# A change to a kernel

A Trainium2 kernel in raw Bass. Each change is traced through the code before it is run; then its result is given, and at the end why.

## The inputs

From the reference program:

~~~python
kernel_name = 'mk_decoder_postln_d2_seqx_r8_d598a5'
~~~

The reference program's inputs, by name, type and shape:

~~~text
x: float32 [32, 128, 128]
ctx_1024: float32 [32, 128, 128]
L0_attn_Wq: float32 [128, 128]
L0_attn_bq: float32 [128]
L0_attn_Wk: float32 [128, 128]
L0_attn_bk: float32 [128]
L0_attn_Wv: float32 [128, 128]
L0_attn_bv: float32 [128]
L0_attn_Wo: float32 [128, 128]
L0_attn_bo: float32 [128]
L0_attn_dist_scale: float32 []
L0_attn_W1: float32 [128, 512]
L0_attn_b1: float32 [512]
L0_attn_W2: float32 [512, 128]
L0_attn_b2: float32 [128]
L0_attn_ln1_g: float32 [128]
L0_attn_ln1_b: float32 [128]
L0_attn_ln2_g: float32 [128]
L0_attn_ln2_b: float32 [128]
L0_xattn_Wq: float32 [128, 128]
L0_xattn_bq: float32 [128]
L0_xattn_Wk: float32 [128, 128]
L0_xattn_bk: float32 [128]
L0_xattn_Wv: float32 [128, 128]
L0_xattn_bv: float32 [128]
L0_xattn_Wo: float32 [128, 128]
L0_xattn_bo: float32 [128]
L0_ffn_Wg: float32 [8, 128]
L0_ffn_W1: float32 [8, 256, 128]
L0_ffn_b1: float32 [8, 256]
L0_ffn_W2: float32 [8, 256, 128]
L0_ffn_b2: float32 [8, 256]
L0_ffn_W3: float32 [8, 128, 256]
L0_ffn_b3: float32 [8, 128]
L1_attn_w_qkv: float32 [128, 384]
L1_attn_w_proj: float32 [128, 128]
L1_attn_b_proj: float32 [128]
L1_xattn_Wi: float32 [128, 128]
L1_xattn_bi: float32 [128]
L1_xattn_Wg: float32 [128, 128]
L1_xattn_bg: float32 [128]
L1_xattn_A: float32 [128, 128]
L1_xattn_Bm: float32 [128, 128]
L1_xattn_Wo: float32 [128, 128]
L1_xattn_bo: float32 [128]
L1_xattn_decay: float32 [1, 16, 1]
L1_ffn_switch_w: float32 [128, 8]
L1_ffn_switch_b: float32 [8]
L1_ffn_w1: float32 [8, 128, 512]
L1_ffn_b1: float32 [8, 512]
L1_ffn_w2: float32 [8, 512, 128]
L1_ffn_b2: float32 [8, 128]
~~~

## The kernel

This version passes the check below. Parts that the changes do not touch are left out, as marked.

~~~python
from contextlib import ExitStack
import numpy as np
import concourse.bass as bass
from concourse import mybir
F32 = mybir.dt.float32
BF16 = mybir.dt.bfloat16
I32 = mybir.dt.int32
U32 = mybir.dt.uint32
ACT = mybir.ActivationFunctionType
ALU = mybir.AluOpType
AX = mybir.AxisListType
P = 128
BATCH = 32
SLOTS = 4
TURNS = BATCH // SLOTS
# ... lines 16 to 23 left out
EXPERTS = 8
# ... lines 25 to 27 left out
REGION = TOKENS + P
# ... lines 29 to 35 left out
        self.eng, self.sem, self.turn, self.per_turn, self.count = eng, sem, turn, per_turn, 0
    def mark(self, ins):
        ins.then_inc(self.sem, 1)
        self.count += 1
        return self.sem, self.turn * self.per_turn + self.count
# ... lines 41 to 44 left out
LEAD = 8
def give_leads(eng, ctx):
    for sem in ctx.led:
# ... lines 48 to 53 left out
    def sem(self, name, lead=0):
        self.sems.append(self.nc.alloc_semaphore(name))
        if lead:
            self.led.append(self.sems[-1])
        return self.sems[-1]
# ... lines 59 to 61 left out
def stand_alone(eng, c):
    eng.sem_inc(c["stood"], 1)
# ... lines 64 to 67 left out
def repeat(ap, n):
    return ap.unsqueeze(1).to_broadcast([ap.shape[0], n, ap.shape[1]])
# ... lines 70 to 78 left out
ROWS = tuple((n, P) for n in ("a_bv", "a_bo", "a_b2", "ln1_g", "ln1_b", "ln2_g", "ln2_b", "x_bv", "x_bo", "l_bo")) + (
    ("iota8", EXPERTS), ("row_base", EXPERTS), ("gate1_b", EXPERTS), ("iota_tiles", TILES0), ("ds_col", 1))
PARTS = 4
def load_constants(nc, ctx, d):
    c = dict()
    loads = []
    def sb(name, shape, dt=F32):
        return ctx.enter_context(nc.sbuf_tensor("c_" + name, shape, dt))
    def packed(name, members):
        tile, at = sb(name, [P, sum(n for _, n in members)]), 0
# ... lines 89 to 96 left out
    rows, n = packed("rows", ROWS)
# ... lines 98 to 147 left out
def norm_buffers(nc, ctx, tag, c):
    def sb(name, shape):
        return ctx.enter_context(nc.sbuf_tensor(f"{tag}_{name}", shape, F32))
# ... lines 151 to 153 left out
def dve_norm_begin(nc, dve, n, chain, src, src_step, gain=None):
    steps = list(src_step)
    for s in range(SLOTS):
        chain.wait(steps[s])
        steps[s] = chain.mark(nc.vector.bn_stats(n["stats"][s][:], src[s]))
# ... lines 159 to 161 left out
        steps[s] = chain.mark(nc.vector.bn_aggr(n["mv"][:, s, :], n["stats"][s][:]))
# ... lines 163 to 169 left out
def dve_norm_end(nc, dve, n, chain, index, src, steps, dst, offset=None, free=None, done=None):
    steps = list(steps)
    dve.wait_ge(n["rstd_ready"], index + 1)
    for s in range(SLOTS):
        if free:
            free(s)
        if offset:
            chain.wait(steps[s])
# ... lines 178 to 182 left out
        if done is None:
            steps[s] = chain.mark(ins)
        else:
            ins.then_inc(done[0], 1)
            steps[s] = done[0], done[2] + done[1] * SLOTS + (s + 1)
    return steps
def dve_norm(nc, dve, n, chain, index, src, src_step, dst, affine=None, free=None, done=None):
    gain, offset = affine or (None, None)
    steps = dve_norm_begin(nc, dve, n, chain, src, src_step, gain)
    return dve_norm_end(nc, dve, n, chain, index, src, steps, dst, offset, free, done)
def pool_norm(nc, pool, n, c, index):
    pool.wait_ge(n["var_ready"], index + 1)
    nc.gpsimd.tensor_tensor(n["rstd"][:], n["ve"][:], c["minus_half"][:], ALU.pow).then_inc(n["rstd_ready"], 1)
def banks(nc, ctx, tag):
    def by_slot(name):
        return [ctx.enter_context(nc.psum_tensor(f"{tag}_bank_{name}{s}", [P, 512], F32)) for s in range(SLOTS)]
    return dict(x=by_slot("x"), y=by_slot("y"))
LOGITS, COUNTS = 2, 3
def route_buffers(nc, ctx, tag, picks):
    def sb(name, shape, dt=F32):
        return ctx.enter_context(nc.sbuf_tensor(f"{tag}_{name}", shape, dt))
    def sem(name, lead=0):
        return ctx.sem(f"{tag}_{name}", lead)
    return dict(picks=picks, logits=sb("logits", [P, SLOTS, EXPERTS]), top=sb("top", [P, SLOTS, 8]),
                at=sb("at", [P, SLOTS, 8], U32), at_f=sb("at_f", [P, SLOTS, 8]),
# ... lines 208 to 214 stand in the diff
                scattered=[sem(f"scattered{s}") for s in range(SLOTS)], rows_free=sem("rows_free", LEAD))
def pe_logits(nc, pe, r, bank, xT, gate):
    for s in range(SLOTS):
        last = nc.tensor.matmul(bank[LOGITS][:, s * EXPERTS:(s + 1) * EXPERTS], lhsT=xT[s], rhs=gate[:],
                                start=True, stop=True)
    last.then_inc(r["logits_done"], 1)
def pe_count(nc, pe, r, c, bank, turn):
    pe.wait_ge(r["hot_ready"], turn + 1)
    for s in range(SLOTS + 1):
        out = bank[COUNTS][:, s * EXPERTS:(s + 1) * EXPERTS]
        for before in range(s):
            last = nc.tensor.matmul(out, lhsT=c["ones"][:], rhs=r["any"][:, before, :], start=before == 0,
                                    stop=s == SLOTS and before == s - 1)
        if s < SLOTS:
            nc.tensor.matmul(out, lhsT=c["tri"][:], rhs=r["any"][:, s, :], start=s == 0, stop=True)
    last.then_inc(r["counted"], 1)
def dve_route(nc, dve, r, c, chain, turn, bank, gate_bias, kept):
    picks, taken = r["picks"], kept["taken"]
    wide = [P, SLOTS, EXPERTS]
    def of_turn(big, q):
        return big[:, bass.ds(turn * SLOTS, SLOTS), q:q + 1].rearrange("p n o -> p (n o)")
    dve.wait_ge(r["logits_done"], turn + 1)
    logits = bank[LOGITS][:, 0:SLOTS * EXPERTS].rearrange("p (s e) -> p s e", e=EXPERTS)
    if gate_bias is None:
        step = chain.mark(nc.vector.tensor_copy(r["logits"][:], logits))
    else:
        step = chain.mark(nc.vector.tensor_tensor(r["logits"][:], logits, repeat(gate_bias[:], SLOTS), ALU.add))
    chain.wait(step)
    stand_alone(dve, c)
    steps = [chain.mark(nc.vector.max(r["top"][:, s, :], r["logits"][:, s, :])) for s in range(SLOTS)]
    for s in range(SLOTS):
        chain.wait(steps[s])
        stand_alone(dve, c)
        step = chain.mark(nc.vector.max_index(r["at"][:, s, :], r["top"][:, s, :], r["logits"][:, s, :]))
    nc.vector.tensor_tensor(r["gap"][:], (r["logits"] if picks == 1 else r["top"])[:],
                            r["top"][:, :, 0:1].to_broadcast(wide), ALU.subtract).then_inc(r["gap_ready"], 1)
# ... lines 251 to 253 left out
        step = chain.mark(nc.vector.tensor_tensor(r["hot"][q][:], repeat(c["iota8"][:], SLOTS),
                                                  r["at_f"][:, :, q:q + 1].to_broadcast(wide), ALU.is_equal))
    chain.wait(step)
    if picks == 2:
        nc.vector.tensor_tensor(r["any"][:], r["hot"][0][:], r["hot"][1][:], ALU.add).then_inc(r["hot_ready"], 1)
# ... lines 259 to 262 left out
        step = chain.mark(nc.vector.reduce_sum(r["den"][:], r["ex"][:], AX.X))
    else:
        step = chain.mark(nc.vector.tensor_scalar_add(r["den"][:], r["ex"][:, :, 1], 1.0))
# ... lines 266 to 268 left out
    nc.vector.tensor_copy(of_turn(kept["weights"], 0), r["den"][:])
    if picks == 2:
        nc.vector.tensor_tensor(of_turn(kept["weights"], 1), r["den"][:], r["ex"][:, :, 1], ALU.mult)
    dve.wait_ge(r["counted"], turn + 1)
    counts = bank[COUNTS][:, 0:(SLOTS + 1) * EXPERTS].rearrange("p (s e) -> p s e", e=EXPERTS)
    step = chain.mark(nc.vector.tensor_tensor(r["place"][:], counts[:, 0:SLOTS, :], repeat(taken[:], SLOTS), ALU.add))
    chain.wait(step)
    after = chain.mark(nc.vector.tensor_tensor(taken[:], counts[:, SLOTS, :], taken[:], ALU.add))
    steps = [chain.mark(nc.vector.tensor_tensor(r["put"][q][:], r["hot"][q][:], r["place"][:], ALU.mult))
# ... lines 278 to 280 left out
        step = chain.mark(nc.vector.reduce_sum(of_turn(kept["rows"], q), r["put"][q][:], AX.X))
# ... lines 282 to 284 left out
    nc.vector.tensor_copy(r["row_u"][:], kept["rows"][:, bass.ds(turn * SLOTS, SLOTS), :]).then_inc(r["rows_ready"], 1)
    chain.wait(after)
def act_route(nc, act, r, turn):
    act.wait_ge(r["gap_ready"], turn + 1)
    nc.scalar.activation(r["ex"][:], r["gap"][:], ACT.Exp).then_inc(r["ex_ready"], 1)
# ... lines 290 to 296 left out
def pool_scattered(pool, r, turn):
    for s in range(SLOTS):
        pool.wait_ge(r["scattered"][s], (turn + 1) * (16 * r["picks"]))
        pool.sem_inc(r["rows_free"], 1)
def table_buffers(nc, ctx, kept, tag):
    def sb(name, shape, dt=F32):
        return ctx.enter_context(nc.sbuf_tensor(f"{tag}_{name}", shape, dt))
# ... lines 304 to 315 left out
def write_pads(eng, pad, t, sorted_rows, half):
    eng.wait_ge(t["free_ready"], 1)
    rows = load_registers(eng, t["name"], t["free"][0:1, half * SLOTS:(half + 1) * SLOTS], EXPERTS * REGION - P)
# ... lines 319 to 322 left out
def dve_table(nc, dve, c, kept, t, returned=True):
# ... lines 324 to 335 left out
    step(nc.vector.tensor_tensor(need_f[:], kept["taken"][:], c["row_base"][:], ALU.subtract))
# ... lines 337 to 348 left out
    step(nc.vector.tensor_tensor(weighed[:], past[:], repeat(need[:], tiles), ALU.mult))
    step(nc.vector.reduce_sum(first[:], weighed[:], AX.X))
    step(nc.vector.tensor_tensor(tile[:], tile[:], first[:], ALU.subtract))
    step(nc.vector.tensor_scalar_mul(row[:], expert[:], float(REGION)))
    step(nc.vector.scalar_tensor_tensor(out=row[:], in0=tile[:], scalar=float(P), in1=row[:],
                                        op0=ALU.mult, op1=ALU.add))
# ... lines 355 to 361 left out
    step(nc.vector.scalar_tensor_tensor(out=shift[:], in0=shift[:], scalar=float(P), in1=c["row_base"][:],
                                        op0=ALU.mult, op1=ALU.subtract))
    nc.vector.tensor_copy(jump[:, 0:1], shift[:, 0:1])
    step(nc.vector.tensor_tensor(jump[:, 1:EXPERTS], shift[:, 1:EXPERTS], shift[:, 0:EXPERTS - 1], ALU.subtract))
    rows = kept["rows"][:, 0:BATCH, :].rearrange("p n k -> p (n k)")
    step(nc.vector.tensor_tensor(over[:], bcast(rows, EXPERTS), repeat(c["row_base"][:], n_rows), ALU.is_ge))
    step(nc.vector.tensor_tensor(over[:], over[:], repeat(jump[:], n_rows), ALU.mult))
    step(nc.vector.reduce_sum(moved[:], over[:], AX.X))
    step(nc.vector.tensor_tensor(out_f[:], moved[:], rows, ALU.add))
    nc.vector.memset(kept["weights"][:, BATCH:, :], 0.0)
    nc.vector.memset(kept["out_rows"][:, BATCH:, :], 0)
    step(nc.vector.tensor_copy(kept["out_rows"][:, 0:BATCH, :].rearrange("p n k -> p (n k)"), out_f[:]))
def ring(nc, ctx, name, shape, n, dt=F32):
    return [ctx.enter_context(nc.sbuf_tensor(f"{name}_{k}", shape, dt)) for k in range(n)]
SHIFT = 4
FRAME = 2 * G
# ... lines 378 to 386 stand in the diff
    return (place // G, n, place % G) if 0 <= n < BATCH else None
ENCODE_TICKS = range(-11, FRAME * (BATCH + SHIFT) + 64)
UNIT_NUMBER = {tick: k for k, tick in enumerate(t for t in ENCODE_TICKS if unit_at(t))}
# ... lines 390 to 397 left out
LATE = 4
VEC_TURNS = turns([("bias", 0)] + [use for tick in ENCODE_TICKS for use in (
    ("back0", at(tick, 6)), ("qk_wo1", frame_at(tick, -8, 48)), ("wo0_w2", frame_at(tick, 10, 18)), ("back1", at(tick, 43)),
    ("logits", group_at(tick, 61)), ("counts", group_at(tick, 69))) if use[1] is not None])
ACT_TURNS = turns([("bias", 0)] + [use for tick in ENCODE_TICKS for use in (
    ("mix0_v0", frame_at(tick, 8, -8)), ("x2_x3", at(tick, 27, BATCH + LATE)), ("q1v1", at(tick, 28)),
    ("x_x1_mix1", frame_at(tick, -11, 13, 45)), ("hidden", at(tick, 14))) if use[1] is not None])
def phase_encode(nc, c, d, scr, keep, experts0):
    with Phase(nc) as ctx:
        def sem(name, lead=0):
            return ctx.sem("e_" + name, lead)
        def tiles(name, shape, n=2):
            return ring(nc, ctx, "e_" + name, shape, n)
        def bank(name):
            return ctx.enter_context(nc.psum_tensor(f"e_bank_{name}", [P, 512], F32))
# ... lines 413 to 415 left out
        kept = keep["route0"]
# ... lines 417 to 427 left out
        x2, x3, xT23 = tiles("x2", [P, P]), tiles("x3", [P, P], 10), tiles("x2T_x3T", [P, 2, P], 7)
# ... lines 429 to 434 left out
        vec_written, vec_read, act_written, act_read = sem("vec_written"), sem("vec_read"), sem("act_written"), sem("act_read")
# ... lines 436 to 447 left out
        def _(sp):
            give_leads(sp, ctx)
            def load(n):
                if n >= 4:
                    sp.wait_ge(act_written, ACT_TURNS["x_x1_mix1", n - 6] + 1)
# ... lines 453 to 457 left out
            sp.wait_ge(act_written, ACT_TURNS["x_x1_mix1", -2] + 1)
            load_experts(sp, keep, experts0, d, ("m_wgv", "m_wd", "m_bgv", "m_bd"))
            for tick in ENCODE_TICKS:
                if (n := at(tick, -8)) is not None:
                    sp.wait_ge(act_read, ACT_TURNS["x_x1_mix1", n - 2] + 1)
                    sp.dma_start(dram_tile(scr["ctxT"], n), xc[n % 6][:, P:2 * P]).then_inc(ctx_saved[n % 6], 16)
                    if n + 4 < BATCH:
                        load(n + 4)
                if (n := at(tick, 56)) is not None:
                    sp.wait_ge(x3_ready, n + 1)
                    sp.dma_start(dram_tile(scr["x3"], n), x3[n % 10][:]).then_inc(x3_saved[n % 10], 16)
            write_pads(sp, c["zeros"], table, scr["sorted0"], 0)
# ... lines 470 to 475 left out
        def _(pool):
            def power(kind, n):
                slot = 2 * kind + n % 2
                pool.wait_ge(var_ready[kind], n + 1)
                nc.gpsimd.tensor_tensor(rstd[slot][:], ve[slot][:], c["minus_half"][:, 0:1], ALU.pow).then_inc(rstd_ready[kind], 1)
# ... lines 481 to 486 stand in the diff
                if (n := at(tick, 20)) is not None:
                    power(1, n)
                if (n := at(tick, 51)) is not None:
# ... lines 490 to 492 left out
                if (n := at(tick, -8)) is not None:
                    pool.wait_ge(x_loaded[n % 4], (n // 4) * 32 + 32)
                    if n == 0:
                        pool.wait_ge(vec_read, 1)
                    if n >= 4:
                        pool.wait_ge(vec_read, VEC_TURNS["wo0_w2", n - 3] + 1)
# ... lines 499 to 502 left out
                if (n := at(tick, -6)) is not None:
                    pool.wait_ge(vec_read, VEC_TURNS["qk_wo1", n - 1] + 1)
# ... lines 505 to 507 left out
                if (n := at(tick, 26)) is not None:
                    pool.wait_ge(x2_ready, n + 1)
                    if n >= 4:
                        pool.wait_ge(vec_read, VEC_TURNS["qk_wo1", n + 2] + 1)
                    nc.gpsimd.tensor_tensor(x2_bo[n % 4][:], x2[n % 2][:], bo[:, 1, :], ALU.add).then_inc(x2_bo_ready, 1)
                if (n := at(tick, 13)) is not None:
                    pool.wait_ge(x1_ready, n + 1)
                    if n >= 3:
                        pool.wait_ge(vec_read, VEC_TURNS["wo0_w2", n - 1] + 1)
                    nc.gpsimd.tensor_tensor(x1_b2[n % 3][:], x1[n % 2][:], c["a_b2"][:], ALU.add).then_inc(x1_b2_ready, 1)
                if (n := at(tick, 29)) is not None:
                    if n >= 2:
# ... lines 520 to 536 stand in the diff
                pe.wait_ge(probs_ready, k + 1)
                if k:
                    pe.wait_ge(probs_t_ready, k)
                for j in range(G):
                    last = nc.tensor.transpose(turned_bank[:, j * P:(j + 1) * P], pr[k % 3][:, j, :], c["ident"][:])
                last.then_inc(probs_turned, 1)
            def weigh(att, n, g, k):
                pe.wait_ge(probs_t_ready, k + 1)
                if g == 0:
                    pe.wait_ge(act_read, (ACT_TURNS["q1v1", n] if att else ACT_TURNS["mix0_v0", n - 1]) + 1)
# ... lines 547 to 557 left out
            def window(k, g):
                bank_free(k - G + g)
                nc.tensor.matmul(quad[:, g, :], lhsT=c["ident_bf"][:], rhs=repeat(c["window_bf"][:], G), start=True, stop=False)
# ... lines 561 to 564 left out
            def scores(att, n, k):
                if att:
                    pe.wait_ge(k1_ready, n + 1)
                    pe.wait_ge(act_read, ACT_TURNS["q1v1", n] + 1)
# ... lines 569 to 571 left out
                for g in range(G):
                    rows = slice(32 * g, 32 * g + 32)
# ... lines 574 to 583 left out
            for tick in ENCODE_TICKS:
                place = tick % FRAME
# ... lines 586 to 640 left out
                if (n := at(tick, 6)) is not None:
                    pe.wait_ge(mix_copied, UNIT_NUMBER[8 * n] // G + 1)
                    pe.wait_ge(vec_read, VEC_TURNS["back0", n])
# ... lines 644 to 649 left out
                if (n := at(tick, 43)) is not None:
                    pe.wait_ge(mix_copied, UNIT_NUMBER[8 * n + 36] // G + 1)
                    pe.wait_ge(vec_read, VEC_TURNS["back1", n])
# ... lines 653 to 655 left out
                if (n := at(tick, 28)) is not None:
                    pe.wait_ge(act_read, ACT_TURNS["q1v1", n])
                    nc.tensor.matmul(act_bank[:, 0:P], lhsT=c["x_wq"][:], rhs=xT23[n % 7][:, 0, :], start=True, stop=True)
                    nc.tensor.matmul(act_bank[:, P:2 * P], lhsT=xc[n % 6][:, P:2 * P], rhs=c["x_wv"][:], start=True, stop=True)\
                        .then_inc(act_written, 1)
                if (f := frame_at(tick, -11, 13, 45)) is not None:
                    pe.wait_ge(act_read, ACT_TURNS["x_x1_mix1", f])
# ... lines 663 to 669 left out
                    if (n := at(tick, 45)) is not None:
                        pe.wait_ge(vec_read, VEC_TURNS["back1", n] + 1)
                        last = nc.tensor.transpose(act_bank[:, 3 * P:4 * P], mix[1][:], c["ident"][:])
                    last.then_inc(act_written, 1)
                if (n := at(tick, 14)) is not None:
                    pe.wait_ge(act_read, ACT_TURNS["hidden", n])
                    for k in range(FF1 // P):
# ... lines 677 to 698 stand in the diff
        def _(act):
            def read(name, n):
                act.wait_ge(act_written, ACT_TURNS[name, n] + 1)
            read("bias", 0)
            nc.scalar.activation(bvT[:].rearrange("p a t -> p (a t)"), act_bank[:, 0:2 * P], ACT.Copy).then_inc(act_read, 1)
            act.wait_ge(buffers_set, 2)
            for tick in ENCODE_TICKS:
# ... lines 706 to 721 left out
                if (f := frame_at(tick, 9, -7)) is not None:
                    read("mix0_v0", f)
# ... lines 724 to 728 left out
                    last.then_inc(act_read, 1)
                if (n := at(tick, 27, BATCH + LATE)) is not None:
                    read("x2_x3", n)
                    both = slice(0 if n < BATCH else 1, 2 if n >= LATE else 1)
                    nc.scalar.activation(xT23[n % 7][:, both, :], act_bank[:, 0:2 * P].rearrange("p (a t) -> p a t", t=P)[:, both, :],
                                         ACT.Copy).then_inc(act_read, 1)
                if (n := at(tick, 29)) is not None:
                    read("q1v1", n)
                    nc.scalar.activation(q1[n % 2][:], act_bank[:, 0:P], ACT.Identity, bias=c["x_bq"][:])
                    nc.scalar.activation(va[1][n % 3][:, :, 0:DH], act_bank[:, P:2 * P].rearrange("p (h d) -> p h d", d=DH), ACT.Copy)\
                        .then_inc(act_read, 1)
                if (f := frame_at(tick, -10, 14, 46)) is not None:
                    read("x_x1_mix1", f)
# ... lines 742 to 749 left out
                    last.then_inc(act_read, 1)
                if (n := at(tick, 15)) is not None:
                    read("hidden", n)
                    for k in range(FF1 // P):
                        last = nc.scalar.activation(hid[n % 2][:, k * P:(k + 1) * P], act_bank[:, k * P:(k + 1) * P], ACT.Relu,
                                                    bias=c["a_b1"][:, k:k + 1])
                    last.then_inc(act_read, 1)
                if unit_at(tick - 1):
# ... lines 758 to 765 stand in the diff
        @block.vector
        def _(dve):
            for k in range(3):
# ... lines 769 to 774 stand in the diff
            dve.wait_ge(buffers_set, 1)
            for k in range(3):
                nc.vector.memset(va[0][k][:, :, DH:DH + 1], 1.0)
# ... lines 778 to 781 left out
            def read(name, n):
                dve.wait_ge(vec_written, VEC_TURNS[name, n] + 1)
# ... lines 784 to 796 left out
            def sums(att, n):
                read(f"back{att}", n)
                nc.vector.reciprocal(rs[att][:], vec_bank[:].rearrange("p (h c) -> p h c", c=VC)[:, :, DH]).then_inc(rsum_ready[att], 1)
            def scaled(att, n):
                dve.wait_ge(rsum_ready[att], n + 1)
                if n:
                    dve.wait_ge(act_read, (ACT_TURNS["x_x1_mix1", n + 4] if att else ACT_TURNS["mix0_v0", n]) + 1)
                nc.vector.tensor_tensor(mix[att][:].rearrange("p (h d) -> p h d", d=DH),
# ... lines 805 to 823 stand in the diff
                nc.vector.tensor_tensor(r["gap"][:], r["top"][:], r["top"][:, :, 0:1].to_broadcast(wide), ALU.subtract)\
                    .then_inc(r["gap_ready"], 1)
                chain.wait(step)
                chain.wait(chain.mark(nc.vector.tensor_copy(r["at_f"][:], r["at"][:])))
                for q in range(2):
                    step = chain.mark(nc.vector.tensor_tensor(r["hot"][q][:], repeat(c["iota8"][:], SLOTS),
# ... lines 830 to 862 stand in the diff
            for tick in ENCODE_TICKS:
                if unit_at(tick):
                    (att, n, g), k = unit_at(tick), UNIT_NUMBER[tick]
# ... lines 866 to 869 left out
                    if att or light(tick):
                        nc.vector.tensor_reduce(nmax[k % 4][:], bank, AX.X, ALU.max, negate=True).then_inc(max_ready, 1)
# ... lines 872 to 880 left out
                if (f := frame_at(tick, 11, 19)) is not None:
                    read("wo0_w2", f)
# ... lines 883 to 888 left out
                    last.then_inc(vec_read, 1)
# ... lines 890 to 948 left out
                if (n := at(tick, 55)) is not None:
                    dve.wait_ge(rstd_ready[3], n + 1)
                    if n >= 10:
                        dve.wait_ge(x3_saved[n % 10], n // 10 * 16)
                        dve.wait_ge(r["rows_free"], LEAD + n - 9)
                    nc.vector.tensor_scalar(x3[n % 10][:], sub4[n % 2][:], mv[6 + n % 2][:, 0:1], rstd[6 + n % 2][:],
# ... lines 955 to 962 left out
                    scaled(0, n)
                if (n := at(tick, 23)) is not None:
                    chain.wait(shaped)
# ... lines 966 to 980 stand in the diff
        return ctx.enter_context(nc.sbuf_tensor(name + tag, shape, F32))
    resident = dict(streamed=ring(nc, ctx, "streamed" + tag, [P, FF1 + BLOCKS1], UPS)) if not up else dict(up=sb("up", [P, EXPERTS, FF1]), up_b=sb("up_b", [P, EXPERTS, FF1]))
    return dict(down=sb("down", [P, EXPERTS, down, P]), down_b=sb("down_b", [P, EXPERTS, P]), **resident)
# ... lines 984 to 989 left out
AHEAD = 8
LAG = 2
def phase_experts(nc, c, keep, kept, e, tag, gated, sorted_rows, out_rows, loaded):
    with Phase(nc) as ctx:
        def sb(name, shape, n=SLOTS):
            return ring(nc, ctx, f"{tag}_{name}", shape, n)
        def sem(name):
            return ctx.sem(f"{tag}_{name}")
# ... lines 998 to 1002 left out
        rows, rowsT, pre, h, hT, y = (sb("rows", [P, P], AHEAD), sb("rowsT", [P, P]), sb("pre", [P, FF1]), sb("h", [P, hidden]),
# ... lines 1004 to 1123 left out
def gather_buffers(nc, ctx, tag, picks, sets=1):
    def sb(name, shape, dt=F32):
        return [ctx.enter_context(nc.sbuf_tensor(f"{tag}_{name}{h}", shape, dt)) for h in range(sets)]
    return dict(picks=picks, rows=sb("g_rows", [P, SLOTS, picks], U32), weights=sb("g_weights", [P, SLOTS, picks]),
                y=[[[ctx.enter_context(nc.sbuf_tensor(f"{tag}_g_y{h}_{q}_{s}", [P, P], F32)) for s in range(SLOTS)]
                    for q in range(picks)] for h in range(sets)],
                rows_ready=ctx.sem(f"{tag}_g_rows_ready"),
                gathered=[[ctx.sem(f"{tag}_g_gathered{h}_{s}") for s in range(SLOTS)] for h in range(sets)])
def pool_gather(nc, pool, g, c, kept, turn, src, h=0):
    nc.gpsimd.tensor_copy(g["weights"][h][:], kept["weights"][:, bass.ds(turn * SLOTS, SLOTS), :])
    nc.gpsimd.tensor_copy(g["rows"][h][:], kept["out_rows"][:, bass.ds(turn * SLOTS, SLOTS), :]).then_inc(g["rows_ready"], 1)
    pool.wait_ge(g["rows_ready"], turn + 1)
    stand_alone(pool, c)
    for s in range(SLOTS):
        for q in range(g["picks"]):
            nc.gpsimd.indirect_dma_start(out=g["y"][h][q][s][:], out_offset=None, in_=src,
                                         in_offset=bass.IndirectOffsetOnAxis(ap=g["rows"][h][:, s, q:q + 1], axis=0))\
                .then_inc(g["gathered"][h][s], 16)
def due(tick, offset):
    n, rest = divmod(tick - offset, G)
    return n if rest == 0 and 0 <= n < BATCH else None
# ... lines 1145 to 1150 left out
RING = 12
# ... lines 1152 to 1155 left out
def span_at(tick, offset, first=None, second=None):
# ... lines 1157 to 1164 left out
def recur_buffers(nc, ctx):
    def sb(name, shape):
        return ctx.enter_context(nc.sbuf_tensor("r_" + name, shape, F32))
    return dict(tokens=ctx.enter_context(nc.sbuf_tensor("r_tokens", [P, BATCH], U32)),
                hot=ctx.enter_context(nc.sbuf_tensor("r_hot", [P, SLOTS + 2, EXPERTS], BF16)),
                fade=sb("fade", [P, SPAN // 2]), minus_wa=sb("minus_wa", [P, P]), first_row=sb("first_row", [P, P]),
                below=sb("below", [P, EXPERTS]), pad=sb("pad", [P, ROW1]), first_squares=sb("first_squares", [P, 2, SPAN]),
                mem=[sb(f"mem{k}", [P, SPAN]) for k in range(2)], ctxT=sb("ctxT", [P, BATCH, P]), loaded=nc.alloc_semaphore("recur_loaded"),
# ... lines 1173 to 1184 left out
def phase_decode(nc, c, d, keep, scr, xT_all, experts1, recur):
    with Phase(nc) as ctx:
        def sem(name):
            return ctx.sem("d_" + name)
        def tiles(name, shape, n=2):
            return ring(nc, ctx, "d_" + name, shape, n)
        def bank(name):
            return ctx.enter_context(nc.psum_tensor(f"d_bank_{name}", [P, 512], F32))
# ... lines 1193 to 1196 left out
        x3, sub4, x4, x4T, x4_bo = (tiles("x3", [P, P], 4), tiles("sub4", [P, P]), tiles("x4", [P, P]), tiles("x4T", [P, P]),
# ... lines 1198 to 1225 left out
        def _(sp):
            def load(b):
                if b >= 4:
                    sp.wait_ge(joined4, b - 3)
                sp.dma_start(x3[b % 4][:], dram_tile(scr["x3"], b)).then_inc(x3_loaded[b % 4], 16)
# ... lines 1231 to 1239 left out
        def _(pool):
            def gather(b):
                if b >= 4:
                    pool.wait_ge(joined4, b - 3)
                for q in range(2):
                    nc.gpsimd.indirect_dma_start(out=y[q][b % 4][:], out_offset=None, in_=scr["expert_out0"],
                                                 in_offset=bass.IndirectOffsetOnAxis(ap=route["out_rows"][:, b, q:q + 1], axis=0))\
                        .then_inc(gathered[b % 4], 16)
            for tick in TICKS:
                if (b := due(tick, -6)) is not None:
# ... lines 1250 to 1255 left out
                    nc.gpsimd.tensor_tensor(k_place[b % 2][:], repeat(qk[b % 2][:, 1, :], G), bcast(c["mask_q"][:], P), ALU.mult)\
                        .then_inc(k_ready, 1)
                if (b := due(tick, 11)) is not None:
# ... lines 1259 to 1261 left out
                if (b := due(tick, -13)) is not None:
# ... lines 1263 to 1265 left out
                    nc.gpsimd.tensor_tensor(x4_bo[b % 7][:], x4[b % 2][:], c["l_bo"][:], ALU.add).then_inc(x4_bo_ready, 1)
                if (b := due(tick, -17)) is not None:
                    pool.wait_ge(var4_ready, b + 1)
                    nc.gpsimd.tensor_tensor(rstd[b % 4][:], ve[b % 4][:], c["minus_half"][:, 0:1], ALU.pow)\
# ... lines 1270 to 1276 stand in the diff
            pool.wait_ge(recur["loaded"], RECUR_LOADS)
            for k in range(2):
                part = recur["ctxT"][:, :, k * STEPS:(k + 1) * STEPS]
# ... lines 1280 to 1282 left out
        def _(pe):
            def mask(b, g):
                nc.tensor.matmul(quad[:, g, :], lhsT=c["ident_bf"][:], rhs=repeat(c["causal_bf"][:], G), start=True, stop=False)
            def scores(b):
                pe.wait_ge(k_ready, b + 1)
                for g in range(G):
                    rows = slice(32 * g, 32 * g + 32)
                    last = nc.tensor.matmul(quad[:, g, :], lhsT=qk[b % 2][rows, 0, :],
                                            rhs=k_place[b % 2][rows, :, :].rearrange("p j u -> p (j u)"), start=False, stop=True)
# ... lines 1292 to 1529 left out
def phase_recurrent(nc, c, d, scr, keep, e, xT_all, experts1):
    with Phase(nc) as ctx:
        def sb(name, shape, dt=F32):
            return ctx.enter_context(nc.sbuf_tensor("n_" + name, shape, dt))
        def sem(name):
            return ctx.sem("n_" + name)
# ... lines 1536 to 1539 left out
        kept = keep["route1"]
        states = sb("states", [P, P, BATCH])
        later_squares = sb("squares", [P, SPANS - 2, SPAN])
        fade, minus_wa, first_row, below, pad, tokens, hot, mem = (
# ... lines 1544 to 1552 left out
        raw, logits, gap = sb("raw", [P, SLOTS, EXPERTS]), sb("logits", [P, SLOTS, EXPERTS]), sb("gap", [P, SLOTS, EXPERTS])
        ex, total = sb("ex", [P, SLOTS, EXPERTS]), sb("total", [P, SLOTS])
        top, cand, pick = sb("top", [P, SLOTS]), sb("cand", [P, SLOTS, EXPERTS]), sb("pick", [P, SLOTS])
        counts, place, put = sb("counts", [P, SLOTS + 1, EXPERTS]), sb("place", [P, SLOTS, EXPERTS]), sb("put", [P, SLOTS, EXPERTS])
        row_u = [sb(f"row_u{k}", [P, SLOTS], U32) for k in range(2)]
# ... lines 1558 to 1565 left out
        logits_done, logits_kept, hot_ready, counted, counts_kept, rows_ready = (
            sem(n) for n in ("logits_done", "logits_kept", "hot_ready", "counted", "counts_kept", "rows_ready"))
        gaps_ready, ex_ready, tokens_ready, spare_padded, tabled = (
            sem(n) for n in ("gaps_ready", "ex_ready", "tokens_ready", "spare_padded", "tabled"))
        scattered = [sem(f"scattered{k}") for k in range(RING)]
# ... lines 1571 to 1596 left out
        def _(pool):
            chain = Chain(pool, pool_links, 0, 0)
            def scatter(n):
                i, s = divmod(n, SLOTS)
                if s == 0:
                    pool.wait_ge(rows_ready, i + 1)
                    pool.wait_ge(tokens_ready, i + 1)
                nc.gpsimd.indirect_dma_start(out=scr["sorted1"], in_=x6_rows[:, n % RING, :], in_offset=None,
                                             out_offset=bass.IndirectOffsetOnAxis(ap=row_u[i % 2][:, s:s + 1], axis=0))\
                    .then_inc(scattered[n % RING], 16)
# ... lines 1607 to 1750 left out
        def _(dve):
            chain = Chain(dve, links, 0, 0)
            for tick in TICKS_RECUR:
# ... lines 1754 to 1817 left out
                if (i := quad_at(tick, 37)) is not None:
                    dve.wait_ge(counts_kept, i + 1)
                    placed = chain.mark(nc.vector.tensor_tensor(place[:], counts[:, 0:SLOTS, :], repeat(kept["taken"][:], SLOTS),
                                                                ALU.add))
                    chain.wait(placed)
                    taken = chain.mark(nc.vector.tensor_tensor(kept["taken"][:], counts[:, SLOTS, :], kept["taken"][:], ALU.add))
                    put_step = chain.mark(nc.vector.tensor_tensor(put[:], hot[:, 1:SLOTS + 1, :], place[:], ALU.mult))
                if (i := quad_at(tick, 38)) is not None:
                    rows = kept["rows"][:, i * SLOTS:(i + 1) * SLOTS, 0]
# ... lines 1827 to 1839 left out
def phase_last(nc, c, d, keep, kept, e, sorted_rows, out, loaded):
    with Phase(nc) as ctx:
        def sb(name, shape, n):
            return ring(nc, ctx, f"f_{name}", shape, n)
        def sem(name):
            return ctx.sem(f"f_{name}")
# ... lines 1846 to 1848 left out
        rows, up, up_loaded = sb("rows", [P, ROW1], ROWS_RING), e["streamed"], keep["up_loaded"]
        rowsT, hT, y, sub, x7 = sb("rowsT", [P, P], 4), sb("hT", [P, FF1], 4), sb("y", [P, P], 2), sb("sub", [P, P], 4), sb("x7", [P, P], X7_RING)
        stats, ve, mv, rstd = sb("stats", [P, 6], 2), sb("var_eps", [P, 2], 2), sb("mean_var", [P, 2, 2], 2), sb("rstd", [P, 2], 2)
        rows_loaded, scattered = ([sem(f"{name}{s}") for s in range(n)] for name, n in (
            ("rows_loaded", ROWS_RING), ("scattered", X7_RING)))
# ... lines 1854 to 2032 left out
    rows = np.concatenate([out[k] for k, _ in ROWS])
# ... lines 2034 to 2038 left out
    def sb(name, shape, dt=F32):
        return ctx.enter_context(nc.sbuf_tensor("keep_" + name, shape, dt))
    def routing(tag, picks, tiles):
        return dict(picks=picks, tiles=tiles, weights=sb("weights" + tag, [P, BATCH + SLOTS, picks]),
                     rows=sb("rows" + tag, [P, BATCH + SLOTS, picks]), taken=sb("taken" + tag, [P, EXPERTS]),
                     out_rows=sb("out_rows" + tag, [P, BATCH + SLOTS, picks], U32),
                     tile_expert=sb("tile_expert" + tag, [P, tiles], I32),
                     tile_row=sb("tile_row" + tag, [P, tiles], I32))
# ... lines 2047 to 2051 left out
        keep, scr = keep_buffers(nc, ctx), scratch(nc)
# ... lines 2053 to 2081 left out
~~~

## The check

Each version is built for the chip and then run in the instruction-level simulator with its race detector on. The run must end, and the outputs must be finite and agree with the reference within bounds. A version can fail by a data race, a semaphore race, a deadlock, NaN or inf, wrong values, a read of memory that it has not written, or a refusal by the build. The simulator fills memory that was never written with NaN and refuses most reads of bytes that still belong to an earlier tile.

## Change 1, to the kernel above

~~~diff
--- before.py
+++ after.py
@@ -208,7 +208,7 @@
                 hot=[sb(f"hot{q}", [P, SLOTS, EXPERTS]) for q in range(picks)],
                 any=sb("any", [P, SLOTS, EXPERTS], BF16), place=sb("place", [P, SLOTS, EXPERTS]),
                 put=[sb(f"put{q}", [P, SLOTS, EXPERTS]) for q in range(picks)],
-                row_u=sb("row_u", [P, SLOTS, picks], U32), gap=sb("gap", [P, SLOTS, EXPERTS]),
+                row_u=[sb(f"row_u{k}", [P, SLOTS, picks], U32) for k in range(2)], gap=sb("gap", [P, SLOTS, EXPERTS]),
                 ex=sb("ex", [P, SLOTS, EXPERTS]), den=sb("den", [P, SLOTS]),
                 logits_done=sem("logits_done"), gap_ready=sem("gap_ready"), ex_ready=sem("ex_ready"),
                 hot_ready=sem("hot_ready"), counted=sem("counted"), rows_ready=sem("rows_ready", LEAD),
@@ -378,9 +378,15 @@
 def at(tick, offset, count=BATCH):
     n, rest = divmod(tick - offset, FRAME)
     return n if rest == 0 and 0 <= n < count else None
+GROUP_FIRST = [0] + list(range(SLOTS - 1, BATCH, SLOTS))
+GROUP_SIZE = [b - a for a, b in zip(GROUP_FIRST, GROUP_FIRST[1:] + [BATCH])]
+GROUPS = len(GROUP_SIZE)
 def group_at(tick, offset):
     n = at(tick, offset)
-    return n if n is not None and n % SLOTS == SLOTS - 1 else None
+    ends = [GROUP_FIRST[i] + GROUP_SIZE[i] - 1 for i in range(GROUPS)]
+    return ends.index(n) if n in ends else None
+def groups_with(s, i):
+    return sum(size > s for size in GROUP_SIZE[:i + 1])
 def unit_at(tick):
     frame, place = divmod(tick, FRAME)
     n = frame - SHIFT * (place // G)
@@ -481,6 +487,14 @@
             def by_place(att, n):
                 nc.gpsimd.tensor_tensor(k_place[att][n % 2][:], repeat(qkk[n % 6][:, 1 + att, :], G), bcast(c["mask_q"][:], P), ALU.mult)\
                     .then_inc((k0_ready, k1_ready)[att], 1)
+            def scatter(i, s):
+                if s == 0:
+                    pool.wait_ge(r["rows_ready"], LEAD + i + 1)
+                    stand_alone(pool, c)
+                for q in range(2):
+                    nc.gpsimd.indirect_dma_start(
+                        out=scr["sorted0"], out_offset=bass.IndirectOffsetOnAxis(ap=r["row_u"][i % 2][:, s, q:q + 1], axis=0),
+                        in_=x3[(GROUP_FIRST[i] + s) % 10][:], in_offset=None).then_inc(r["scattered"][s], 16)
             for tick in ENCODE_TICKS:
                 if (n := at(tick, 12)) is not None:
                     power(0, n)
@@ -520,17 +534,18 @@
                         pool.wait_ge(scores_done, UNIT_NUMBER[8 * n + 20] // G + 1)
                     by_place(1, n)
                 for s in range(SLOTS):
-                    if (n := group_at(tick, (74, 78, 82, 86)[s])) is not None:
-                        if s == 0:
-                            pool.wait_ge(r["rows_ready"], LEAD + n // SLOTS + 1)
-                            stand_alone(pool, c)
-                        for q in range(2):
-                            nc.gpsimd.indirect_dma_start(
-                                out=scr["sorted0"], out_offset=bass.IndirectOffsetOnAxis(ap=r["row_u"][:, s, q:q + 1], axis=0),
-                                in_=x3[(n - 3 + s) % 10][:], in_offset=None).then_inc(r["scattered"][s], 16)
-                if (n := group_at(tick, 94)) is not None:
-                    pool_scattered(pool, r, n // SLOTS)
-                    pool.drain()
+                    i = group_at(tick, 74 + 4 * s)
+                    if i is not None and i < GROUPS - 2 and s < GROUP_SIZE[i]:
+                        scatter(i, s)
+                if (i := group_at(tick, 74)) is not None and i >= GROUPS - 2:
+                    for s in range(GROUP_SIZE[i]):
+                        scatter(i, s)
+                if (i := group_at(tick, 94)) is not None:
+                    for s in range(GROUP_SIZE[i]):
+                        pool.wait_ge(r["scattered"][s], groups_with(s, i) * 32)
+                        pool.sem_inc(r["rows_free"], 1)
+                    if i < GROUPS - 2:
+                        pool.drain()
         @block.tensor
         def _(pe):
             def turn(k):
@@ -677,22 +692,23 @@
                         last = nc.tensor.matmul(act_bank[:, k * P:(k + 1) * P], lhsT=c["a_w1"][:, k * P:(k + 1) * P],
                                                 rhs=x1T[n % 2][:], start=True, stop=True)
                     last.then_inc(act_written, 1)
-                if (n := group_at(tick, 61)) is not None:
-                    pe.wait_ge(act_read, ACT_TURNS["x2_x3", n + LATE] + 1)
-                    pe.wait_ge(vec_read, VEC_TURNS["logits", n])
-                    for s in range(SLOTS):
+                if (i := group_at(tick, 61)) is not None:
+                    pe.wait_ge(act_read, ACT_TURNS["x2_x3", GROUP_FIRST[i] + GROUP_SIZE[i] - 1 + LATE] + 1)
+                    pe.wait_ge(vec_read, VEC_TURNS["logits", i])
+                    for s in range(GROUP_SIZE[i]):
                         last = nc.tensor.matmul(vec_bank[:, s * EXPERTS:(s + 1) * EXPERTS],
-                                                lhsT=xT23[(n - 3 + LATE + s) % 7][:, 1, :], rhs=c["gate0"][:], start=True, stop=True)
+                                                lhsT=xT23[(GROUP_FIRST[i] + LATE + s) % 7][:, 1, :], rhs=c["gate0"][:], start=True, stop=True)
                     last.then_inc(vec_written, 1)
-                if (n := group_at(tick, 69)) is not None:
-                    pe.wait_ge(r["hot_ready"], n // SLOTS + 1)
-                    pe.wait_ge(vec_read, VEC_TURNS["counts", n])
-                    for s in range(SLOTS + 1):
+                if (i := group_at(tick, 69)) is not None:
+                    pe.wait_ge(r["hot_ready"], i + 1)
+                    pe.wait_ge(vec_read, VEC_TURNS["counts", i])
+                    size = GROUP_SIZE[i]
+                    for s in range(size + 1):
                         out = vec_bank[:, s * EXPERTS:(s + 1) * EXPERTS]
                         for before in range(s):
                             last = nc.tensor.matmul(out, lhsT=c["ones"][:], rhs=r["any"][:, before, :], start=before == 0,
-                                                    stop=s == SLOTS and before == s - 1)
-                        if s < SLOTS:
+                                                    stop=s == size and before == s - 1)
+                        if s < size:
                             nc.tensor.matmul(out, lhsT=c["tri"][:], rhs=r["any"][:, s, :], start=s == 0, stop=True)
                     last.then_inc(vec_written, 1)
         @block.scalar
@@ -758,8 +774,8 @@
                     k = UNIT_NUMBER[tick - 1]
                     act.wait_ge(probs_turned, k + 1)
                     nc.scalar.activation(pt[k % 2][:], turned_bank[:], ACT.Copy).then_inc(probs_t_ready, 1)
-                if (n := group_at(tick, 67)) is not None:
-                    act_route(nc, act, r, n // SLOTS)
+                if (i := group_at(tick, 67)) is not None:
+                    act_route(nc, act, r, i)
             write_pads(act, c["zeros"], table, scr["sorted0"], 1)
             load_function(nc, c, ACT.Silu)
             pads_written(act, table, 1)
@@ -769,6 +785,8 @@
                 nc.vector.memset(va[0][k][:], 0.0)
                 last = nc.vector.memset(va[1][k][:], 0.0)
             last.then_inc(buffers_set, 1)
+            for k in ("top", "at"):
+                nc.vector.memset(r[k][:], 0)
             nc.vector.tensor_copy(kept["taken"][:], c["row_base"][:])
             for k, name in enumerate(("a_bq", "a_bk", "x_bk")):
                 nc.vector.tensor_copy(bias3[:, k:k + 1], c[name][:])
@@ -805,19 +823,19 @@
                                         vec_bank[:].rearrange("p (h c) -> p h c", c=VC)[:, :, 0:DH],
                                         bcast(rs[att][:], DH), ALU.mult).then_inc(vec_read, 1)
             def of_turn(big, i, q):
-                return big[:, i * SLOTS:(i + 1) * SLOTS, q:q + 1].rearrange("p n o -> p (n o)")
-            def copied(n):
-                read("logits", n)
-                if n // SLOTS:
-                    dve.wait_ge(r["ex_ready"], n // SLOTS)
+                return big[:, GROUP_FIRST[i]:GROUP_FIRST[i] + GROUP_SIZE[i], q:q + 1].rearrange("p n o -> p (n o)")
+            def copied(i):
+                read("logits", i)
+                if i:
+                    dve.wait_ge(r["ex_ready"], i)
                 nc.vector.tensor_copy(r["logits"][:], vec_bank[:, 0:SLOTS * EXPERTS].rearrange("p (s e) -> p s e", e=EXPERTS))\
                     .then_inc(vec_read, 1)
-            def picked(n):
+            def picked(i):
                 wide = [P, SLOTS, EXPERTS]
-                dve.wait_ge(vec_read, VEC_TURNS["logits", n] + 1)
+                dve.wait_ge(vec_read, VEC_TURNS["logits", i] + 1)
                 stand_alone(dve, c)
-                steps = [chain.mark(nc.vector.max(r["top"][:, s, :], r["logits"][:, s, :])) for s in range(SLOTS)]
-                for s in range(SLOTS):
+                steps = [chain.mark(nc.vector.max(r["top"][:, s, :], r["logits"][:, s, :])) for s in range(GROUP_SIZE[i])]
+                for s in range(GROUP_SIZE[i]):
                     chain.wait(steps[s])
                     stand_alone(dve, c)
                     step = chain.mark(nc.vector.max_index(r["at"][:, s, :], r["top"][:, s, :], r["logits"][:, s, :]))
@@ -830,33 +848,34 @@
                                                               r["at_f"][:, :, q:q + 1].to_broadcast(wide), ALU.is_equal))
                 chain.wait(step)
                 nc.vector.tensor_tensor(r["any"][:], r["hot"][0][:], r["hot"][1][:], ALU.add).then_inc(r["hot_ready"], 1)
-            def counted(n):
-                i, taken = n // SLOTS, kept["taken"]
-                read("counts", n)
+            def counted(i):
+                taken, size = kept["taken"], GROUP_SIZE[i]
+                read("counts", i)
                 counts = vec_bank[:, 0:(SLOTS + 1) * EXPERTS].rearrange("p (s e) -> p s e", e=EXPERTS)
-                place = chain.mark(nc.vector.tensor_tensor(r["place"][:], counts[:, 0:SLOTS, :], repeat(taken[:], SLOTS), ALU.add))
+                place = chain.mark(nc.vector.tensor_tensor(r["place"][:, 0:size, :], counts[:, 0:size, :], repeat(taken[:], size), ALU.add))
                 dve.wait_ge(r["ex_ready"], i + 1)
                 den = chain.mark(nc.vector.tensor_scalar_add(r["den"][:], r["ex"][:, :, 1], 1.0))
                 chain.wait(place)
-                nc.vector.tensor_tensor(taken[:], counts[:, SLOTS, :], taken[:], ALU.add).then_inc(vec_read, 1)
+                nc.vector.tensor_tensor(taken[:], counts[:, size, :], taken[:], ALU.add).then_inc(vec_read, 1)
                 return place, den
-            def placed(n, place, den):
-                i = n // SLOTS
+            def placed(i, place, den):
+                size = GROUP_SIZE[i]
                 chain.wait(den)
                 den = chain.mark(nc.vector.reciprocal(r["den"][:], r["den"][:]))
                 chain.wait(place)
-                steps = [chain.mark(nc.vector.tensor_tensor(r["put"][q][:], r["hot"][q][:], r["place"][:], ALU.mult)) for q in range(2)]
+                steps = [chain.mark(nc.vector.tensor_tensor(r["put"][q][:, 0:size, :], r["hot"][q][:, 0:size, :], r["place"][:, 0:size, :], ALU.mult)) for q in range(2)]
                 chain.wait(den)
                 stand_alone(dve, c)
-                nc.vector.tensor_copy(of_turn(kept["weights"], i, 0), r["den"][:])
-                nc.vector.tensor_tensor(of_turn(kept["weights"], i, 1), r["den"][:], r["ex"][:, :, 1], ALU.mult)
+                nc.vector.tensor_copy(of_turn(kept["weights"], i, 0), r["den"][:, 0:size])
+                nc.vector.tensor_tensor(of_turn(kept["weights"], i, 1), r["den"][:, 0:size], r["ex"][:, 0:size, 1], ALU.mult)
                 for q in range(2):
                     chain.wait(steps[q])
-                    step = chain.mark(nc.vector.reduce_sum(of_turn(kept["rows"], i, q), r["put"][q][:], AX.X))
+                    step = chain.mark(nc.vector.reduce_sum(of_turn(kept["rows"], i, q), r["put"][q][:, 0:size, :], AX.X))
                 chain.wait(step)
-                dve.wait_ge(r["rows_free"], LEAD + i * SLOTS)
+                if i >= 2:
+                    dve.wait_ge(r["rows_free"], LEAD + GROUP_FIRST[i - 1])
                 stand_alone(dve, c)
-                nc.vector.tensor_copy(r["row_u"][:], kept["rows"][:, i * SLOTS:(i + 1) * SLOTS, :]).then_inc(r["rows_ready"], 1)
+                nc.vector.tensor_copy(r["row_u"][i % 2][:, 0:size, :], kept["rows"][:, GROUP_FIRST[i]:GROUP_FIRST[i] + size, :]).then_inc(r["rows_ready"], 1)
             read("bias", 0)
             nc.vector.tensor_tensor(bo[:, 0, :], vec_bank[:, 0:P], c["a_bo"][:], ALU.add)
             nc.vector.tensor_tensor(bo[:, 1, :], vec_bank[:, P:2 * P], c["x_bo"][:], ALU.add).then_inc(vec_read, 1)
@@ -966,15 +985,15 @@
                     spread2 = spread(2, n, sub3[n % 2][:])
                     mean2 = mean(2, n, spread2)
                     variance(2, n, mean2)
-                if (n := group_at(tick, 62)) is not None:
-                    copied(n)
-                if (n := group_at(tick, 63)) is not None:
-                    picked(n)
-                if (n := group_at(tick, 70)) is not None:
-                    place_step, den_step = counted(n)
-                if (n := group_at(tick, 71)) is not None:
-                    placed(n, place_step, den_step)
-            dve.wait_ge(r["rows_ready"], LEAD + TURNS)
+                if (i := group_at(tick, 62)) is not None:
+                    copied(i)
+                if (i := group_at(tick, 70)) is not None:
+                    place_step, den_step = counted(i)
+                if (i := group_at(tick, 71)) is not None:
+                    placed(i, place_step, den_step)
+                if (i := group_at(tick, 63)) is not None:
+                    picked(i)
+            dve.wait_ge(r["rows_ready"], LEAD + GROUPS)
             dve_table(nc, dve, c, keep["route0"], table)
 def expert_buffers(nc, ctx, tag, down, up=True):
     def sb(name, shape):
@@ -1270,7 +1289,7 @@
                         .then_inc(rstd4_ready, 1)
                 if (b := due(tick, -26)) is not None and b in (12, 22):
                     pool.drain()
-                if (b := due(tick, -25)) is not None:
+                if (b := due(tick, -21)) is not None:
                     gather(b)
                 if tick == 104:
                     pool.drain()
~~~

### Trace

**1. Hunks in order.**
- `row_u` becomes two tiles `[P, 4, 2]` U32.
- `GROUP_FIRST`, `GROUP_SIZE`, `GROUPS` and `groups_with` are new; `group_at` returns a group index.
- Pool gets `scatter(i, s)`, which uses `x3`, `row_u[i % 2]` and `scattered[s]`. Its issue loop changes and the drain is dropped for the last two groups.
- PE logits and counts on `vec_bank` take a group size.
- ACT's `act_route` takes the index.
- DVE memsets `top` and `at`; `copied` takes the group index; `picked`, `counted` and `placed` become sized; `placed` now runs ahead of `picked`; the last `rows_ready` wait uses `GROUPS`.
- The decode `gather` moves from -25 to -21.

**2. Numbers.** `rows = slice(32 * g, 32 * g + 32)` over `range(G)` on 128 partitions gives G = 4 and FRAME = 8. `GROUP_FIRST` is 0, 3, 7, ..., 27, 31 and the sizes are 3, 4, 4, 4, 4, 4, 4, 4, 1, so GROUPS = 9. The ends are 2, 6, ..., 30, 31. Group 0 has logits at tick 77, counts at 85, scatter from 90 and its wait at 110. Group 7 has logits 301, counts 309, scatter 314, wait 334. Group 8 has 309, 317, 322 and 342. The ticks run to 351, so all are reached.

**3. `row_u` as a list.** Growth is 32 bytes per partition. `dve_route` still writes `r["row_u"][:]`, which would be a list. No printed line calls it: encode has its own `counted` and `placed`, and recurrent has its own `row_u`. Any call would be in omitted lines, so the point carries no verdict.

**4. Same-tick turns at 309.** Does the bank order hold when logits 8 and counts 7 share a tick? `VEC_TURNS` lists logits before counts, PE tests `group_at(tick, 61)` before 69, and DVE at 310 runs `copied(8)` before `counted(7)`. PE's counts 7 waits on `vec_read` reaching its turn, which is met by `copied(8)`. `copied(8)` needs `ex_ready` 8, given by `act_route(7)` at tick 307. Counts 7 needs `hot_ready` 8, from `picked(7)` at 303. There is no cycle.

**5. Transposed rows.** Group 8 reads `xT23[35 % 7]`, written by ACT at tick 27 + 280 = 307, and PE waits for `ACT_TURNS["x2_x3", 35] + 1`. Group 0 reads slots 4, 5, 6 and waits for turn 6, at tick 75. Both are ordered.

**6. Partial groups.** Group 0 writes 24 logit columns while `copied` reads 32. Columns 24:32 hold earlier data, because the bias turn already used 0:2P of that bank. The Trainium skill's PSUM page says a start clears status bits and leaves data readable, and `max` for slot 3 is skipped. `gap` and `at_f` read all slots, and slot 3 of `top` and `at` was set by the new memsets. Those memsets precede `copied(0)` on the in-order DVE, and `picked` waits for `copied`'s own `vec_read`. Group 8's slots 1 to 3 hold group 7's finite values. `place`, `put`, `weights` and `rows` are written only for `size` slots.

**7. Counts loop.** For size 1, s = 0 does the `tri` product; s = 1 does one `ones` product with start and stop, into columns 8:16. `counts[:, size, :]` reads those. For size 3 the total is at columns 24:32. Both match the reads.

**8. `placed` before `picked`.** At 311 `placed(7)` reads `hot` and `ex`, then `picked(8)` overwrites `hot`. Would the old order lose data? Yes, and the moved block prevents that. `any` for group 7 was consumed before `counted(7)` passed its `vec_written` wait. `ex` is rewritten only after group 8's `gap_ready`, which follows `placed(7)` on DVE.

**9. `row_u` and `x3` reuse.** `placed(8)` writes `row_u[0]`, last read by group 6, after `rows_free` reaches 8 + 27; 27 tokens are groups 0 to 6. `placed(2)` waits 8 + 3, exactly group 0. The `x3` wait for n = 13 asks for 8 + 4, met only when group 1 is done (tick 142, ahead of tick 159). These close, provided each `rows_free` increment truly means its scatter landed.

**10. Scatter counts.** `scattered[0]` gains 32 per group. Through group 6 it holds 7 * 32 = 224. `scattered[3]` skips groups 0 and 8, and `groups_with(3, i)` agrees.

**11. Can one wait on `scattered[s]` see two groups in flight?** Middle case, groups 1 and 2: group 1 (end 6) scatters at 122 to 134 and is awaited at 142; group 2 (end 10) scatters from 154, after that wait in Pool's order. Closed. Last case: `scatter(7, 0..3)` goes out at tick 314, `scatter(8, 0)` at tick 322, and only at 334 does Pool run `pool.wait_ge(r["scattered"][0], 8 * 32)`. So group 8's two DMAs, each with `.then_inc(r["scattered"][s], 16)` on `scattered[0]`, are issued before the wait for 256.

**12. Does anything order them?** `scatter(8, 0)` waits for `rows_ready` at LEAD + 9. `placed(8)` gives it after `rows_free` 8 + 27, which covers groups 0 to 6 only. Group 7's `rows_free` increments come after the very wait at issue. No drain lies between, because `i < GROUPS - 2` excludes group 7, and a drain would stand after the wait anyway. From 224, four DMAs can add 64; any 32 of them meet 256.

**13. Does one Pool queue order them?** The Trainium skill's DMA page says a queue does not order completion across the 16 engines, and warns that two in-flight DMAs sharing a semaphore can satisfy the earlier wait with the later one's increments. That is this shape. The other printed DMA waits avoid it with a semaphore per slot or a wait for the full total. Whether the checker treats this queue as ordered for increments is not shown.

**14. Consequence.** Data damage is unlikely: no later token reuses group 7's `x3`, and the tick 342 wait for 288 covers all of `scattered[0]`. The other slots' waits are exact. The fault lies in the wait itself.

**15. Decode gather.** At -21 it still precedes the `ALU.pow` for the same b at -17, and `joined4` ≥ b - 3 still guards `y`. DVE's join tick is omitted, so no verdict rests on it.

**16. Weighing.** Routing, bank turns and buffer reuse close. The remaining fault is the wait for 256 on `scattered[0]`, which group 7's and group 8's increments can both meet on every build of this order. The forecast is a semaphore race, with a pass possible if the checker counts one queue's DMAs as ordered.

Verdict before the run: it fails with a semaphore race (chance of passing: 36 in 100).

### Result

The version failed with a semaphore race.

~~~text
SemaphoreRace: Pool (I-1436) waits for semaphore $114 e_scattered0 >= 256, which can be met by Pool (I-1405) (incremented it to 240), Pool (I-1408) (incremented it to 256) and also by Pool (I-1431) (incremented it to 272), Pool (I-1434) (incremented it to 288): on hardware the wait may pass after either.
~~~

## Trying a fix

Step 11 found it: I-1436 is group 7's wait for 256 on `e_scattered0`; I-1405 and I-1408 are likely `scatter(7, 0)`, I-1431 and I-1434 `scatter(8, 0)`. All four are issued before the wait, so it must count all of them and ask for 288.

~~~diff
--- before.py
+++ after.py
@@ -543,5 +543,5 @@
                 if (i := group_at(tick, 94)) is not None:
                     for s in range(GROUP_SIZE[i]):
-                        pool.wait_ge(r["scattered"][s], groups_with(s, i) * 32)
+                        pool.wait_ge(r["scattered"][s], groups_with(s, i if i < GROUPS - 2 else GROUPS - 1) * 32)
                         pool.sem_inc(r["rows_free"], 1)
                     if i < GROUPS - 2:
~~~

At tick 334 group 7 now waits for 9 * 32 = 288 on `scattered[0]`, the full total, so no increment stays uncounted. Slots 1 to 3 keep their totals. No deadlock arises: group 8 was issued at 322, and `placed(8)` needs only `rows_free` 35, from groups 0 to 6. No space or semaphore is added. What remains is a fault that the first one hid, perhaps in the moved decode `gather` or the dropped drains. Chance of passing: 84 in 100.

The patched version passed the check.

The pass confirms that asking for the full total ends the race; the patched version was not run on a chip. It cures the fault and keeps both groups in flight, but group 7's `rows_free` increments now also wait for group 8's two DMAs. "Must count" is too strong: group 7's wait before `scatter(8, 0)` would do. "Needs only `rows_free` 35" is too narrow: before `placed(8)`, `counted(8)` waits for `read("counts", i)` and `ex_ready`. No printed wait needs group 7's `rows_free` increments, so the conclusion about deadlock stands. The `gather` and drain hunks were not tested alone.

## Why change 1 failed

The deciding rule is in the message and in the Trainium skill's DMA page: DMAs in flight on one queue are not ordered in completion, so a shared count that is less than everything issued does not tell which landed. In the first kernel each group's wait came before the next group's scatter.

The chip could pass the wait early, but in the printed code nothing is harmed: the largest printed `rows_free` waits are LEAD + 27 and LEAD + 22.

The trace in hindsight. The forecast was right. Steps 11 and 12 decided it and hold. Step 9 is false where it says the wait for n = 13 is "met only when group 1 is done": group 0 gives 3 increments, so LEAD + 4 is met by the first of group 1's four, after `scattered[0]`, which covers the slot `x3[3]` being reused. Step 13's doubt whether this queue counts as ordered for increments is settled: for these four DMAs it does not. Step 14's view that data survives stands on the printed code, not on a chip run. Steps 3 and 15 rest partly on left-out lines; the patched version passed with the moved gather in it, but no run tested that hunk alone.

To carry over. When a change lets a second batch of DMAs be issued before the first batch's wait, check whether both increment the same semaphore and whether that wait asks for less than everything issued; if so, the later DMAs can help to meet it, unless something else orders their increments after those that the wait counts.
